# A change to a kernel

A Trainium2 kernel in raw Bass. Each change is traced through the code before it is run; then its result is given, and at the end why.

## The inputs

From the reference program:

~~~python
kernel_name = 'mk_xattn_ffn_d4_seqx_r4_b090d6'
~~~

The reference program's inputs, by name, type and shape:

~~~text
x: float32 [2, 1024, 256]
ctx_1024: float32 [2, 77, 256]
fside_Bx16xSxS2_0: float32 [2, 16, 1024, 77]
mask_Bx1xS2_ik0: int32 [2, 1, 77]
mask_Bx1xSxS2_bf0: bool [2, 1, 1024, 77]
L0_xattn_Wq: float32 [1024, 256]
L0_xattn_bq: float32 [1024]
L0_xattn_Wk: float32 [1024, 256]
L0_xattn_bk: float32 [1024]
L0_xattn_Wv: float32 [1024, 256]
L0_xattn_bv: float32 [1024]
L0_xattn_Wo: float32 [256, 1024]
L0_xattn_bo: float32 [256]
L0_ffn_W_in: float32 [256, 1024]
L0_ffn_b_in: float32 [1024]
L0_ffn_W_out: float32 [1024, 256]
L0_ffn_b_out: float32 [256]
L1_xattn_Wq: float32 [256, 256]
L1_xattn_Wk: float32 [256, 256]
L1_xattn_Wv: float32 [256, 256]
L1_xattn_Wo: float32 [256, 256]
L1_xattn_W1: float32 [1024, 256]
L1_xattn_b1: float32 [1024]
L1_xattn_W2: float32 [256, 1024]
L1_xattn_b2: float32 [256]
L1_xattn_g1: float32 [256]
L1_xattn_be1: float32 [256]
L1_xattn_g2: float32 [256]
L1_xattn_be2: float32 [256]
L1_ffn_ln1_g: float32 [256]
L1_ffn_ln1_b: float32 [256]
L1_ffn_w_qkv: float32 [256, 768]
L1_ffn_b_qkv: float32 [768]
L1_ffn_w_o: float32 [256, 256]
L1_ffn_b_o: float32 [256]
L1_ffn_ln2_g: float32 [256]
L1_ffn_ln2_b: float32 [256]
L1_ffn_gate_w: float32 [256, 8]
L1_ffn_gate_b: float32 [8]
L1_ffn_W1: float32 [8, 256, 1024]
L1_ffn_b1: float32 [8, 1024]
L1_ffn_W2: float32 [8, 1024, 256]
L1_ffn_b2: float32 [8, 256]
L2_ffn_Wg: float32 [256, 8]
L2_ffn_bg: float32 [8]
L2_ffn_W1: float32 [8, 256, 1024]
L2_ffn_b1: float32 [8, 1024]
L2_ffn_W2: float32 [8, 1024, 256]
L2_ffn_b2: float32 [8, 256]
L3_xattn_wq: float32 [256, 256]
L3_xattn_bq: float32 [256]
L3_xattn_wk: float32 [256, 256]
L3_xattn_bk: float32 [256]
L3_xattn_wv: float32 [256, 256]
L3_xattn_bv: float32 [256]
L3_xattn_wo: float32 [256, 256]
L3_xattn_bo: float32 [256]
L3_ffn_Wr: float32 [256, 8]
L3_ffn_br: float32 [8]
L3_ffn_W1: float32 [8, 256, 1024]
L3_ffn_W2: float32 [8, 1024, 256]
~~~

## The kernel

This version passes the check below. Parts that the changes do not touch are left out, as marked.

~~~python
from contextlib import ExitStack
import concourse.bass as bass
from concourse import mybir
ALU = mybir.AluOpType
ACT = mybir.ActivationFunctionType
F32 = mybir.dt.float32
BF16 = mybir.dt.bfloat16
I32 = mybir.dt.int32
U8 = mybir.dt.uint8
AX = mybir.AxisListType.X
P = 128
BATCH, SEQ, D = 2, 1024, 256
TOK = BATCH * SEQ
NT = TOK // P
KD = D // P
KEYS = 77
HEADS, DK = 16, 16
FF = 1024
FB = FF // P
EXPERTS = 8
CH = 512
NCH = TOK // CH
EPS = 1e-5
NEG = -1e9
SEM_RANGES = (range(140, 190), range(190, 240))
ROUND = 12582912.0
class Core:
    def __init__(self, nc, ctx, dram):
        self.nc, self.dram = nc, dram
        sb = lambda name, shape, dt=F32: ctx.enter_context(nc.sbuf_tensor(name, shape, dt))
        self.x = sb("x_resid", [P, NT, D])
        self.xn = sb("x_norm", [P, NT, D])
        self.xnT = sb("x_normT", [P, KD, TOK])
        self.ctxT = sb("ctxT_sb", [P, KD, BATCH * KEYS])
# ... lines 35 to 41 stand in the diff
        self.taken += 1
        return s
    def stage(self, ctx):
        self.side, self.taken = 1 - self.side, 0
        self.nc.gpsimd.sem_clear(SEM_RANGES[self.side])
        return ctx.enter_context(self.nc.Block())
def bcast(ap, n):
    return ap.unsqueeze(0).broadcast_to([n] + list(ap.shape))
def load_inputs(core):
    nc, dram = core.nc, core.dram
# ... lines 52 to 66 stand in the diff
def layer_norm(core, name, src, dst, dstT=None, gainT=None, shiftT=None, gain=None, shift=None, absmax=None):
    nc = core.nc
    with ExitStack() as ctx:
        sb = lambda n, shape, dt=F32: ctx.enter_context(nc.sbuf_tensor(f"{name}_{n}", shape, dt))
        sem = lambda n: core.semaphore(ctx, f"{name}_{n}")
        stats, moments = sb("stats", [P, NT, 6]), sb("moments", [P, NT, 2])
        std, rstd = sb("std", [P, NT]), sb("rstd", [P, NT])
        stats_done, moments_done, std_done, rstd_done = sem("stats"), sem("moments"), sem("std"), sem("rstd")
        tile_normed, transposed, evacuated, gains_in = sem("normed"), sem("transposed"), sem("evac"), sem("gains")
        affine_done = sem("affine")
        if gainT is not None:
            gT, sT = sb("gainT", [P, KD]), sb("shiftT", [P, KD])
        if gain is not None:
            g_bc, s_bc = sb("gain", [P, D]), sb("shift", [P, D])
        block = core.stage(ctx)
        @block.sync
        def _(sp):
            if gainT is not None:
                sp.dma_start(gT[:], gainT).then_inc(gains_in, 16)
                sp.dma_start(sT[:], shiftT).then_inc(gains_in, 16)
                sp.wait_ge(gains_in, 32)
            if gain is not None:
                sp.dma_start(g_bc[:], bcast(gain, P)).then_inc(gains_in, 16)
                sp.dma_start(s_bc[:], bcast(shift, P)).then_inc(gains_in, 16)
                sp.wait_ge(gains_in, 32)
# ... lines 92 to 140 left out
            def _(pe):
                for g in range(NCH):
                    pe.wait_ge(tile_normed, 4 * g + 4)
                    for k in range(KD):
                        for j in range(4):
                            mm = pe.transpose(core.ps[:, 2 * g + k, j * P:(j + 1) * P],
                                              dst[:, 4 * g + j, k * P:(k + 1) * P], core.ident[:])
                        mm.then_inc(transposed, 1)
# ... lines 149 to 153 left out
        block = core.stage(ctx)
        @block.tensor
        def _(pe):
            for g in range(NCH):
                for k in range(KD):
                    for j in range(4):
                        mm = pe.transpose(core.ps[:, 2 * g + k, j * P:(j + 1) * P],
                                          src[:, 4 * g + j, k * P:(k + 1) * P], core.ident[:])
                    mm.then_inc(transposed, 1)
        @block.vector
        def _(dve):
            for g in range(NCH):
                dve.wait_ge(transposed, 2 * g + 2)
                dve.tensor_copy(dstT[:, 1, g * CH:(g + 1) * CH], core.ps[:, 2 * g + 1, :]).then_inc(evacuated, 1)
        @block.scalar
        def _(act):
            for g in range(NCH):
                act.wait_ge(transposed, 2 * g + 1)
                act.copy(dstT[:, 0, g * CH:(g + 1) * CH], core.ps[:, 2 * g, :]).then_inc(evacuated, 1)
def query_softmax_attention(core):
    nc, dram, ps = core.nc, core.dram, core.ps
    W = BATCH * KEYS
    SCALE = 64 ** -0.5
    with ExitStack() as ctx:
        sb = lambda n, shape, dt=F32: ctx.enter_context(nc.sbuf_tensor(f"a0_{n}", shape, dt))
        sem = lambda n: core.semaphore(ctx, f"a0_{n}")
# ... lines 180 to 184 left out
        gT = sb("gT", [P, KD, W])
# ... lines 186 to 190 left out
        loaded, kv_mm, k_sb, v_sb, g_mm, g_sb = sem("loaded"), sem("kv_mm"), sem("k_sb"), sem("v_sb"), sem("g_mm"), sem("g_sb")
        s_mm, chain, bias_ready, exp_done, v_ready, y_mm, y_sb = (
            sem("s_mm"), sem("chain"), sem("bias"), sem("exp"), sem("v"), sem("y_mm"), sem("y_sb"))
        block = core.stage(ctx)
        @block.sync
        def _(sp):
            for dst, key, pat in ((wkT, "L0_WkT", "(k p) f -> p k f"), (wvT, "L0_WvT", "(k p) f -> p k f"),
                                  (wq, "L0_Wq", "(f p) d -> p f d"), (woT, "L0_WoT", "(f p) d -> p f d")):
                sp.dma_start(dst[:], dram[key].rearrange(pat, p=P)).then_inc(loaded, 16)
            for dst, key in ((bq, "L0_bq"), (bk, "L0_bk"), (bv, "L0_bv")):
                sp.dma_start(dst[:], dram[key]).then_inc(loaded, 16)
            sp.dma_start(bo[:], bcast(dram["L0_bo"], P)).then_inc(loaded, 16)
            sp.wait_ge(loaded, 128)
# ... lines 204 to 257 left out
            def link(ins):
                count[0] += 1
                ins.then_inc(chain, 1)
                dve.wait_ge(chain, count[0])
# ... lines 262 to 290 left out
    nc, dram, ps = core.nc, core.dram, core.ps
    with ExitStack() as ctx:
        sb = lambda n, shape, dt=F32: ctx.enter_context(nc.sbuf_tensor(f"q_{n}", shape, dt))
        sem = lambda n: core.semaphore(ctx, f"q_{n}")
# ... lines 295 to 302 left out
        loaded, chain, wq_done, wT_mm, wT_sb, xq_done = sem("loaded"), sem("chain"), sem("wq"), sem("wT_mm"), sem("wT_sb"), sem("xq")
        xT_mm, xT_sb, h_mm, h_sb, xred, hred, hmax_done, hq_done, y_mm, y_sb, scales_done = (
            sem("xT_mm"), sem("xT_sb"), sem("h_mm"), sem("h_sb"), sem("xred"), sem("hred"), sem("hmax"),
            sem("hq"), sem("y_mm"), sem("y_sb"), sem("scales"))
        block = core.stage(ctx)
        @block.sync
        def _(sp):
            sp.dma_start(w_inT[:], dram["L0_WinT"].rearrange("(f p) d -> p f d", p=P)).then_inc(loaded, 16)
            sp.dma_start(w_out[:], dram["L0_Wout"].rearrange("(f p) d -> p f d", p=P)).then_inc(loaded, 16)
            sp.dma_start(b_in[:], dram["L0_bin"]).then_inc(loaded, 16)
            sp.dma_start(b_out[:], bcast(dram["L0_bout"], P)).then_inc(loaded, 16)
            sp.wait_ge(loaded, 64)
        @block.gpsimd
        def _(pool):
            pool.partition_all_reduce(xs[:, 0:1], xmax[:, 0:1], P, bass.bass_isa.ReduceOp.max).then_inc(xred, 1)
            pool.wait_ge(hmax_done, FB * NCH + 1)
            pool.partition_all_reduce(hs[:, 0:1], hmax[:, 0:1], P, bass.bass_isa.ReduceOp.max).then_inc(hred, 1)
# ... lines 320 to 322 left out
            def link(ins):
                count[0] += 1
                ins.then_inc(chain, 1)
                dve.wait_ge(chain, count[0])
# ... lines 327 to 411 left out
        def _(act):
            act.wait_ge(scales_done, 1)
            act.wait_ge(loaded, 64)
            for n in range(FB * NCH):
                c, f = n // FB, n % FB
                act.wait_ge(h_mm, n + 1)
                act.activation(hid[:, f, c * CH:(c + 1) * CH], ps[:, n % 4, :], ACT.Gelu, bias=b_in[:, f:f + 1],
                               scale=scale[:, f:f + 1]).then_inc(h_sb, 1)
def headed_cross_attention(core, name, wqT, wkT, wvT, woT, out, bias=None, mask=None, bq=None, bk=None, bv=None):
    nc, dram, ps = core.nc, core.dram, core.ps
    W = BATCH * KEYS
    HW = 4 * KEYS
    with ExitStack() as ctx:
        sb = lambda n, shape, dt=F32: ctx.enter_context(nc.sbuf_tensor(f"{name}_{n}", shape, dt))
        sem = lambda n: core.semaphore(ctx, f"{name}_{n}")
# ... lines 427 to 434 left out
        rs, on, oT = sb("rs", [P, 2, HEADS]), sb("on", [P, 2, D]), sb("oT", [P, 2, KD, P])
# ... lines 436 to 441 left out
        loaded, bias_in = sem("loaded"), [sem(f"bias{i}") for i in range(3)]
        q_mm, q_sb, kv_mm, k_sb, kbd_done, v_sb, ones_done, limit_done = (
            sem("q_mm"), sem("q_sb"), sem("kv_mm"), sem("k_sb"), sem("kbd"), sem("v_sb"), sem("ones"), sem("limit"))
        s_mm, s_sb, chain, s_ready, exp_done, pT_mm, pT_sb, o_mm, o_sb, oT_mm, oT_sb, y_mm, y_sb = (
            sem(x) for x in ("s_mm", "s_sb", "chain", "s_ready", "exp", "pT_mm", "pT_sb", "o_mm", "o_sb", "oT_mm", "oT_sb", "y_mm", "y_sb"))
        loads = 5 + (3 if bq is not None else 0) + (1 if mask is not None else 0)
        block = core.stage(ctx)
# ... lines 449 to 466 left out
        def _(pool):
            pool.memset(vh[:, :, :, DK:DK + 1], 1.0).then_inc(ones_done, 1)
        @block.vector
        def _(dve):
            count = [0]
            def link(ins):
                count[0] += 1
                ins.then_inc(chain, 1)
                dve.wait_ge(chain, count[0])
# ... lines 476 to 497 left out
            def scores(t):
# ... lines 499 to 504 left out
                if bias is not None:
                    dve.wait_ge(bias_in[t % 3], 16 * (t // 3 + 1))
                    ins = dve.tensor_tensor(si, raw, bt[:, t % 3, :, :].rearrange("p (c h) k -> p c h k", c=4), ALU.add)
                else:
                    ins = dve.tensor_tensor(si, raw, bt[:, t, :].unsqueeze(1).unsqueeze(1).broadcast_to([P, 4, 4, KEYS]), ALU.min)
# ... lines 510 to 609 left out
def plain_cross_attention(core):
    nc, dram, ps = core.nc, core.dram, core.ps
    with ExitStack() as ctx:
        sb = lambda n, shape, dt=F32: ctx.enter_context(nc.sbuf_tensor(f"a2_{n}", shape, dt))
        sem = lambda n: core.semaphore(ctx, f"a2_{n}")
        ctx_sb = sb("ctx", [KEYS, BATCH, D])
# ... lines 616 to 619 left out
        loaded, s_mm, chain, s_ready, exp_done, rs_done, pT_mm, pT_sb, y_mm, y_sb = (
            sem(x) for x in ("loaded", "s_mm", "chain", "s_ready", "exp", "rs", "pT_mm", "pT_sb", "y_mm", "y_sb"))
        block = core.stage(ctx)
        PER = 4
        @block.sync
        def _(sp):
            sp.dma_start(ctx_sb[:], dram["ctx"].rearrange("b k d -> k b d")).then_inc(loaded, 16)
            sp.dma_start(mi[:], bcast(dram["mask_ik"], P)).then_inc(loaded, 16)
            sp.wait_ge(loaded, 32)
        @block.tensor
        def _(pe):
# ... lines 631 to 642 left out
            for t in range(NT):
                pe.wait_ge(pT_sb, t // 4 + 1)
                if t >= 4:
                    pe.wait_ge(y_sb, t - 3)
                pe.matmul(ps[:, t % 4, 0:D], pT[:, t, :], ctx_sb[:, t // 8, :], start=True, stop=True).then_inc(y_mm, 1)
        @block.scalar
        def _(act):
            for t in range(NT):
                act.wait_ge(s_ready, t // 8 + 1)
                act.activation(p[:, t, :], s[:, t, :], ACT.Exp, accum_out=sums[:, t:t + 1]).then_inc(exp_done, 1)
            for g in range(NT // 4):
                act.wait_ge(pT_mm, g + 1)
                act.copy(pT[:, 4 * g:4 * g + 4, :], ps[0:KEYS, 4 + g, :].rearrange("p (t n) -> p t n", n=P)).then_inc(pT_sb, 1)
        @block.vector
        def _(dve):
            count = [0]
            def link(ins):
                count[0] += 1
                ins.then_inc(chain, 1)
                dve.wait_ge(chain, count[0])
            dve.wait_ge(loaded, 32)
            link(dve.tensor_scalar(mf[:], mi[:], NEG, None, ALU.mult))
            for b in range(BATCH):
                dve.wait_ge(s_mm, 2 * b + 2)
                sb_ = s[:, 8 * b:8 * b + 8, :]
                for c in range(2):
                    link(dve.scalar_tensor_tensor(s[:, 8 * b + 4 * c:8 * b + 4 * c + 4, :],
                                                  ps[:, 2 * b + c, 0:PER * KEYS].rearrange("p (t k) -> p t k", k=KEYS),
                                                  D ** -0.5, mf[:, b, :].unsqueeze(1).broadcast_to([P, 4, KEYS]), ALU.mult, ALU.add))
                link(dve.tensor_reduce(mx[:, 8 * b:8 * b + 8], sb_, AX, ALU.max))
                dve.tensor_tensor(sb_, sb_, mx[:, 8 * b:8 * b + 8].unsqueeze(2).broadcast_to([P, 8, KEYS]), ALU.subtract).then_inc(s_ready, 1)
            dve.wait_ge(exp_done, NT)
            link(dve.reciprocal(rs[:], sums[:]))
            for t in range(NT):
# ... lines 677 to 683 stand in the diff
        sem = lambda n: core.semaphore(ctx, f"{name}_{n}")
        wg_sb, bg_sb, b2_sb = sb("wg", [P, KD, EXPERTS]), sb("bg", [P, EXPERTS]), sb("b2", [EXPERTS, D])
# ... lines 686 to 695 stand in the diff
        @block.sync
        def _(sp):
            sp.dma_start(wg_sb[:], wg.rearrange("(k p) e -> p k e", p=P)).then_inc(loaded, 16)
            sp.dma_start(bg_sb[:], bcast(bg, P)).then_inc(loaded, 16)
# ... lines 700 to 706 stand in the diff
            for t in range(NT):
                for k in range(KD):
# ... lines 709 to 716 stand in the diff
                mm.then_inc(wT_mm, 1)
                pe.wait_ge(wT_sb, 1)
                for t in range(NT):
                    if t >= 2:
                        pe.wait_ge(y_sb, t - 1)
                    pe.matmul(ps[:, 6 + t % 2, 0:D], ewT[:, t, :], b2_sb[:], start=True, stop=True).then_inc(y_mm, 1)
        @block.scalar
        def _(act):
            act.wait_ge(act_in, 1)
            if kind == "top2":
                act.activation(e2[:], m2[:], ACT.Exp).then_inc(act_out, 1)
            else:
                act.activation(t1[:], lg[:], ACT.Sigmoid).then_inc(act_out, 1)
        @block.vector
        def _(dve):
            count = [0]
            def link(ins):
                count[0] += 1
                ins.then_inc(chain, 1)
                dve.wait_ge(chain, count[0])
# ... lines 737 to 742 left out
            dve.wait_ge(loaded, 16 * loads)
# ... lines 744 to 746 left out
            if kind == "top2":
                first_best(lg, m1, t1)
                link(dve.scalar_tensor_tensor(lg[:], t1[:], -3e38, lg[:], ALU.mult, ALU.add))
                first_best(lg, m2, t2)
                dve.tensor_tensor(m2[:], m2[:], m1[:], ALU.subtract).then_inc(act_in, 1)
                dve.wait_ge(act_out, 1)
# ... lines 753 to 761 stand in the diff
                dve.scalar_tensor_tensor(w8[:], t1[:], 0.5, t1[:], ALU.is_gt, ALU.mult).then_inc(w_done, 1)
            else:
# ... lines 764 to 772 stand in the diff
                for t in range(NT):
                    dve.wait_ge(y_mm, t + 1)
                    dve.tensor_tensor(acc[:, t, :], acc[:, t, :], ps[:, 6 + t % 2, 0:D], ALU.add).then_inc(y_sb, 1)
def feed_forward(core, name, experts, w1, b1, w2, func, acc, ew=None):
    nc, dram, ps = core.nc, core.dram, core.ps
    with ExitStack() as ctx:
        sb = lambda n, shape, dt=F32: ctx.enter_context(nc.sbuf_tensor(f"{name}_{n}", shape, dt))
        sem = lambda n: core.semaphore(ctx, f"{name}_{n}")
        B = min(2, experts)
        w1_sb = [sb(f"w1_{u}", [P, KD, FF]) for u in range(B)]
        w2_sb = [sb(f"w2_{u}", [P, FB, D]) for u in range(B)]
        b1_sb = [sb(f"b1_{u}", [P, FB]) for u in range(B)]
        hid = sb("hid", [P, FB, CH])
        w_in = [sem(f"w_in{u}") for u in range(B)]
        w_free, h_mm, h_sb, y_mm, y_sb = sem("w_free"), sem("h_mm"), sem("h_sb"), sem("y_mm"), sem("y_sb")
        HB, YB = 4, 4
        LOADS = 48 if b1 is not None else 32
        block = core.stage(ctx)
        @block.sync
        def _(sp):
            with sp.Fori(0, experts // B) as i:
                for u in range(B):
                    e = i * B + u
                    sp.wait_ge(w_free, e + 1)
                    sp.dma_start(w1_sb[u][:], w1[bass.ds(e, 1)].rearrange("e (k p) f -> p (e k) f", p=P)).then_inc(w_in[u], 16)
                    sp.dma_start(w2_sb[u][:], w2[bass.ds(e, 1)].rearrange("e (f p) d -> p (e f) d", p=P)).then_inc(w_in[u], 16)
                    if b1 is not None:
                        sp.dma_start(b1_sb[u][:], b1[:, bass.ds(e, 1), :].rearrange("p e f -> p (e f)")).then_inc(w_in[u], 16)
        @block.tensor
        def _(pe):
            pe.sem_inc(w_free, B)
            with pe.Fori(0, experts // B) as i:
                for u in range(B):
                    e = i * B + u
                    pe.wait_ge(w_in[u], LOADS * i + LOADS)
                    for c in range(NCH):
# ... lines 809 to 815 left out
                        for t in range(4):
                            pe.wait_ge(y_sb, e * NT + (4 * c + t + 1))
# ... lines 818 to 820 left out
                            mm.then_inc(y_mm, 1)
                    pe.wait_ge(y_mm, e * NT + NT)
                    pe.sem_inc(w_free, 1)
        @block.scalar
        def _(act):
            act.sem_inc(h_sb, HB)
            with act.Fori(0, experts // B) as i:
                for u in range(B):
                    e = i * B + u
                    act.wait_ge(w_in[u], LOADS * i + LOADS)
                    for c in range(NCH):
                        for f in range(FB):
                            act.wait_ge(h_mm, e * (NCH * FB) + (c * FB + f + 1))
                            bias = b1_sb[u][:, f:f + 1] if b1 is not None else 0.0
                            act.activation(hid[:, f, :], ps[:, f % HB, :], func, bias=bias).then_inc(h_sb, 1)
        @block.vector
        def _(dve):
            dve.sem_inc(y_sb, YB)
            with dve.Fori(0, experts // B) as i:
                for u in range(B):
                    e = i * B + u
                    for t in range(NT):
                        dve.wait_ge(y_mm, e * NT + (t + 1))
                        y = ps[:, HB + t % 4, 0:D]
                        if ew is not None:
                            ins = dve.scalar_tensor_tensor(acc[:, t, :], y, ew[:, bass.ds(e, 1), t], acc[:, t, :], ALU.mult, ALU.add)
# ... lines 847 to 852 stand in the diff
def self_attention(core, acc):
    nc, dram, ps = core.nc, core.dram, core.ps
    KT = SEQ // P
    NP = BATCH * HEADS // 2
    with ExitStack() as ctx:
        sb = lambda n, shape, dt=F32: ctx.enter_context(nc.sbuf_tensor(f"sa_{n}", shape, dt))
        sem = lambda n: core.semaphore(ctx, f"sa_{n}")
# ... lines 860 to 862 left out
        on = sb("on", [P, NT, D])
        with ExitStack() as c2:
            sb2 = lambda n, shape, dt=F32: c2.enter_context(nc.sbuf_tensor(f"sp_{n}", shape, dt))
            sem2 = lambda n: core.semaphore(c2, f"sp_{n}")
# ... lines 867 to 871 left out
            loaded, mm_done, q_sb, chain, split, stored, v_mm, v_sb, ones = (
                sem2("loaded"), sem2("mm"), sem2("q_sb"), sem2("chain"), sem2("split"), [sem2("stored0"), sem2("stored1")], sem2("v_mm"), sem2("v_sb"), sem2("ones"))
# ... lines 874 to 907 left out
            def _(pool):
                pool.memset(vh[:, :, :, DK:DK + 1], 1.0).then_inc(ones, 1)
            @block.scalar
            def _(act):
                act.wait_ge(loaded, 48)
                for n in range(NQ):
                    j = n // NCH
                    act.wait_ge(mm_done, n + 1)
                    if n >= 2:
                        act.wait_ge(split, n - 1)
                    act.activation(q32[:, n % 2, :], ps[:, n % 4, :], ACT.Identity, bias=bqk[:, j:j + 1]).then_inc(q_sb, 1)
# ... lines 919 to 921 left out
                def link(ins):
                    count[0] += 1
                    ins.then_inc(chain, 1)
                    dve.wait_ge(chain, count[0])
# ... lines 926 to 939 left out
        with ExitStack() as c3:
# ... lines 941 to 958 left out
            def _(sp):
                def load_stack(s, u):
                    b, hp = s // (HEADS // 2), s % (HEADS // 2)
                    rows = lambda w_, i: parts[w_, i, hp * 2 * DK:(hp + 1) * 2 * DK, b * SEQ:(b + 1) * SEQ].rearrange("(h p) n -> p h n", p=DK)
# ... lines 963 to 977 left out
            def _(pool):
                for u in range(2):
                    pool.memset(ks[u][SR:SR + PARTS, :, :], 1.0).then_inc(ones_in, 1)
# ... lines 981 to 1049 left out
            def _(dve):
                count = [0]
                def link(ins):
                    count[0] += 1
                    ins.then_inc(chain, 1)
                    dve.wait_ge(chain, count[0])
# ... lines 1056 to 1075 left out
                def finish(s):
# ... lines 1077 to 1080 left out
                    for h in range(2):
                        dst = on[:, b * KT:(b + 1) * KT, (2 * hp + h) * DK:(2 * hp + h + 1) * DK].rearrange("p (g j) d -> p j g d", g=2)
                        ins = dve.tensor_tensor(dst, o[:, :, 2 * h:2 * h + 2, 0:DK],
# ... lines 1084 to 1095 left out
def token_projection(core, name, w, b, acc):
    nc, ps = core.nc, core.ps
    with ExitStack() as ctx:
        w_sb = ctx.enter_context(nc.sbuf_tensor(f"{name}_w", [P, KD, D], F32))
        b_sb = ctx.enter_context(nc.sbuf_tensor(f"{name}_b", [P, D], F32))
        loaded, bias_done, y_mm, y_sb = (core.semaphore(ctx, f"{name}_{n}") for n in ("loaded", "bias", "y_mm", "y_sb"))
        block = core.stage(ctx)
        @block.sync
        def _(sp):
            sp.dma_start(w_sb[:], w.rearrange("(k p) d -> p k d", p=P)).then_inc(loaded, 16)
            sp.dma_start(b_sb[:], bcast(b, P)).then_inc(loaded, 16)
            sp.wait_ge(loaded, 32)
        @block.tensor
        def _(pe):
            pe.wait_ge(loaded, 32)
            for t in range(NT):
                if t >= 4:
                    pe.wait_ge(y_sb, t - 3)
                for k in range(KD):
                    mm = pe.matmul(ps[:, t % 4, 0:D], core.xnT[:, k, t * P:(t + 1) * P], w_sb[:, k, :], start=(k == 0), stop=(k == KD - 1))
                mm.then_inc(y_mm, 1)
        @block.vector
        def _(dve):
            dve.wait_ge(loaded, 32)
            dve.tensor_tensor(acc[:], acc[:], b_sb[:].unsqueeze(1).broadcast_to([P, NT, D]), ALU.add).then_inc(bias_done, 1)
            dve.wait_ge(bias_done, 1)
            for t in range(NT):
                dve.wait_ge(y_mm, t + 1)
                dve.tensor_tensor(acc[:, t, :], acc[:, t, :], ps[:, t % 4, 0:D], ALU.add).then_inc(y_sb, 1)
def add_to(core, name, dst, src, row=None):
# ... lines 1126 to 1131 left out
        loaded = core.semaphore(ctx, f"{name}_loaded")
        block = core.stage(ctx)
        @block.sync
        def _(sp):
            if row is not None:
                sp.dma_start(row_sb[:], bcast(row, P)).then_inc(loaded, 16)
                sp.wait_ge(loaded, 16)
        @block.vector
        def _(dve):
            if row is not None:
                dve.wait_ge(loaded, 16)
            dve.tensor_tensor(dst[:], dst[:], src if row is not None else src[:], ALU.add).then_inc(done, 1)
def store_output(core):
    nc = core.nc
    with ExitStack() as ctx:
        stored = core.semaphore(ctx, "out_stored")
        block = core.stage(ctx)
        @block.sync
        def _(sp):
            sp.dma_start(core.dram["out"].rearrange("b (t p) d -> p (b t) d", p=P), core.x[:]).then_inc(stored, 16)
            sp.wait_ge(stored, 16)
def program(nc, dram, stages=range(1, 9)):
    with ExitStack() as ctx:
        core = Core(nc, ctx, dram)
        x, xn, xnT = core.x, core.xn, core.xnT
# ... lines 1157 to 1160 left out
        if 2 in stages:
            with nc.sbuf_tensor("xmax", [P, 1], F32) as xmax:
                layer_norm(core, "n1", x, xn, absmax=xmax)
                quantised_ffn(core, xmax)
        if 3 in stages:
            layer_norm(core, "n2", x, xn, xnT)
            headed_cross_attention(core, "a1", dram["L1_WqT"], dram["L1_WkT"], dram["L1_WvT"], dram["L1_WoT"], xn, bias=dram["bias"])
            with nc.sbuf_tensor("l1_h", [P, NT, D], F32) as h:
                layer_norm(core, "n3", xn, h, xnT, gainT=dram["L1_g1"], shiftT=dram["L1_be1"])
            add_to(core, "b2", xn, None, row=dram["L1_b2"])
            feed_forward(core, "f1", 1, dram["L1_W1T"], dram["L1_b1"], dram["L1_W2T"], ACT.Gelu, xn)
            layer_norm(core, "n4", xn, xn, gain=dram["L1_g2"], shift=dram["L1_be2"])
            add_to(core, "r1", x, xn)
        if 4 in stages:
            layer_norm(core, "n5", x, xn)
# ... lines 1176 to 1187 stand in the diff
        if 6 in stages:
            layer_norm(core, "n9", x, xn, xnT)
            with nc.sbuf_tensor("ew2", [P, EXPERTS, NT], F32) as ew:
                expert_weights(core, "g2", "threshold", dram["L2_Wg"], dram["L2_bg"], ew, dram["L2_b2"], x)
                feed_forward(core, "m2", EXPERTS, dram["L2_W1"], dram["L2_b1"], dram["L2_W2"], ACT.Relu, x, ew)
        if 7 in stages:
            layer_norm(core, "n10", x, xn, xnT)
            add_to(core, "bo3", x, None, row=dram["L3_bo"])
# ... lines 1196 to 1205 stand in the diff
    g = lambda n: np.asarray(inputs[n])
    t = lambda n: np.ascontiguousarray(np.swapaxes(np.asarray(inputs[n]), -1, -2))
    a = {}
    a["x"] = g("x")
    a["ctx"] = g("ctx_1024")
    a["ctxT"] = np.ascontiguousarray(g("ctx_1024").reshape(BATCH * KEYS, D).T)
# ... lines 1212 to 1240 left out
        a[n] = a[n].reshape(-1, P).T
    for n in ("L1_b1", "L1f_b1", "L2_b1"):
        a[n] = a[n].reshape(-1, FB, P).transpose(2, 0, 1)
    return {k: np.ascontiguousarray(v) for k, v in a.items()}
def constants():
    import numpy as np
# ... lines 1247 to 1255 stand in the diff
    import concourse.bacc as _bacc
    from concourse import mybir as _mybir
    from concourse.bass_utils import run_bass_kernel_spmd as _run
    nc = _bacc.Bacc("TRN2", target_bir_lowering=False, num_devices=1)
    arrays = {**laid_out(inputs), **constants()}
    dram = {n: nc.dram_tensor(n, a.shape, _mybir.dt.from_np(a.dtype), kind="ExternalInput").ap() for n, a in arrays.items()}
# ... lines 1262 to 1266 left out
~~~

## The check

Each version is built for the chip and then run in the instruction-level simulator with its race detector on. The run must end, and the outputs must be finite and agree with the reference within bounds. A version can fail by a data race, a semaphore race, a deadlock, NaN or inf, wrong values, a read of memory that it has not written, or a refusal by the build. The simulator fills memory that was never written with NaN and refuses most reads of bytes that still belong to an earlier tile.

## Change 1, to the kernel above

~~~diff
--- before.py
+++ after.py
@@ -35,7 +35,10 @@
         self.ident = sb("ident", [P, P])
         self.ident_bf = sb("ident_bf", [P, P], BF16)
         self.ps = ctx.enter_context(nc.psum_tensor("banks", [P, 8, CH], F32))
-        self.side, self.taken = 0, 0
+        self.side, self.taken, self.long = 0, 0, 240
+    def next_long_semaphore(self):
+        self.long += 1
+        return self.long - 1
     def semaphore(self, ctx, name):
         s = self.nc.alloc_semaphore(name=name, num=SEM_RANGES[self.side][self.taken])
         ctx.callback(self.nc.release_semaphore, s)
@@ -52,15 +55,22 @@
     with ExitStack() as ctx:
         loaded = core.semaphore(ctx, "in_loaded")
         ident_ready = core.semaphore(ctx, "in_ident")
+        zeros_ready, zeroed = core.semaphore(ctx, "in_zeros"), core.semaphore(ctx, "in_zeroed")
         block = core.stage(ctx)
         @block.sync
         def _(sp):
             sp.dma_start(core.x[:], dram["x"].rearrange("b (t p) d -> p (b t) d", p=P)).then_inc(loaded, 16)
             sp.dma_start(core.ident[:], dram["identity"]).then_inc(loaded, 16)
             sp.dma_start(core.ctxT[:], dram["ctxT"].rearrange("(k p) n -> p k n", p=P)).then_inc(loaded, 16)
+            sp.wait_ge(zeros_ready, 1)
+            all_rows = dram["scratch_rows"].rearrange("(n p) d -> p n d", p=P)
+            for n in range(0, all_rows.shape[1], 8):
+                sp.dma_start(all_rows[:, n:n + 8, :], core.xn[:, 0:8, :]).then_inc(zeroed, 16)
+            sp.wait_ge(zeroed, 16 * (all_rows.shape[1] // 8))
             sp.wait_ge(loaded, 48)
         @block.vector
         def _(dve):
+            dve.memset(core.xn[:, 0:8, :], 0.0).then_inc(zeros_ready, 1)
             dve.wait_ge(loaded, 48)
             dve.tensor_copy(core.ident_bf[:], core.ident[:]).then_inc(ident_ready, 1)
             dve.wait_ge(ident_ready, 1)
@@ -677,7 +687,15 @@
                 dve.wait_ge(y_mm, t + 1)
                 dve.scalar_tensor_tensor(core.x[:, t, :], ps[:, t % 4, 0:D], rs[:, t:t + 1], core.x[:, t, :],
                                          ALU.mult, ALU.add).then_inc(y_sb, 1)
-def expert_weights(core, name, kind, wg, bg, ew, b2, acc):
+class Routing:
+    def __init__(self, core, ctx, name, choices):
+        sb = lambda n, shape, dt=F32: ctx.enter_context(core.nc.sbuf_tensor(f"{name}_{n}", shape, dt))
+        self.choices = choices
+        self.slots = choices * NT + EXPERTS
+        self.place = sb("place", [P, choices, NT], I32)
+        self.weight = sb("weight", [P, choices, NT])
+        self.expert = sb("expert", [1, self.slots], I32)
+def expert_weights(core, name, kind, wg, bg, ew, b2, acc, routing=None):
     nc, dram, ps = core.nc, core.dram, core.ps
     with ExitStack() as ctx:
         sb = lambda n, shape, dt=F32: ctx.enter_context(nc.sbuf_tensor(f"{name}_{n}", shape, dt))
@@ -686,10 +704,24 @@
         rank = sb("rank", [P, EXPERTS])
         lg, t1, t2 = (sb(n, [P, NT, EXPERTS]) for n in ("lg", "t1", "t2"))
         m1, m2, r1, e2 = (sb(n, [P, NT]) for n in ("m1", "m2", "r1", "e2"))
-        w8, ewT = sb("w8", [P, NT, EXPERTS]), sb("ewT", [EXPERTS, NT, P])
+        w8 = sb("w8", [P, NT, EXPERTS])
+        if b2 is not None:
+            ewT = sb("ewT", [EXPERTS, NT, P])
+        if routing is not None:
+            before = sb("before", [P, P])
+            ones = sb("ones", [P, P])
+            chosen = sb("chosen", [P, NT, EXPERTS])
+            base = sb("base", [P, NT + 1, EXPERTS])
+            cum = [sb(f"cum{i}", [P, EXPERTS]) for i in range(2)]
+            start = sb("start", [P, EXPERTS])
+            pf = sb("pf", [P, NT])
+            slot_ids = sb("slot_ids", [1, routing.slots])
+            past = sb("past", [1, routing.slots, EXPERTS])
+            ef = sb("ef", [1, routing.slots])
+            chosen_done, rank_mm, place_done, rows_out = sem("chosen"), sem("rank_mm"), sem("place"), sem("rows_out")
         loaded, g_mm, chain, act_in, act_out, w_done, wT_mm, wT_sb, y_mm, y_sb = (
             sem(x) for x in ("loaded", "g_mm", "chain", "act_in", "act_out", "w", "wT_mm", "wT_sb", "y_mm", "y_sb"))
-        loads = 3 + (b2 is not None)
+        loads = 3 + (b2 is not None) + 2 * (routing is not None)
         block = core.stage(ctx)
         per_token = lambda v: v[:].unsqueeze(2).broadcast_to([P, NT, EXPERTS])
         per_expert = lambda v: v[:].unsqueeze(1).broadcast_to([P, NT, EXPERTS])
@@ -700,7 +732,20 @@
             sp.dma_start(rank[:], bcast(dram["rank"], P)).then_inc(loaded, 16)
             if b2 is not None:
                 sp.dma_start(b2_sb[:], b2).then_inc(loaded, 16)
+            if routing is not None:
+                sp.dma_start(before[:], dram["before"]).then_inc(loaded, 16)
+                sp.dma_start(slot_ids[:], dram["slot_ids"][0:routing.slots].unsqueeze(0)).then_inc(loaded, 16)
             sp.wait_ge(loaded, 16 * loads)
+        if routing is not None:
+            @block.gpsimd
+            def _(pool):
+                pool.memset(ones[:], 1.0).then_inc(chosen_done, 1)
+                for k in range(routing.choices):
+                    pool.wait_ge(place_done, k + 1)
+                    for t in range(NT):
+                        pool.indirect_dma_start(dram["scratch_rows"], bass.IndirectOffsetOnAxis(ap=routing.place[:, k, t:t + 1], axis=0),
+                                                core.xn[:, t, :], None, bounds_check=(routing.slots - 1) * P + P - 1).then_inc(rows_out, 16)
+                pool.wait_ge(rows_out, 16 * routing.choices * NT)
         @block.tensor
         def _(pe):
             pe.wait_ge(loaded, 16 * loads)
@@ -709,8 +754,13 @@
                     mm = pe.matmul(ps[:, 0, t * EXPERTS:(t + 1) * EXPERTS], core.xnT[:, k, t * P:(t + 1) * P], wg_sb[:, k, :],
                                    start=(k == 0), stop=(k == KD - 1))
             mm.then_inc(g_mm, 1)
+            if routing is not None:
+                pe.wait_ge(chosen_done, 2)
+                pe.matmul(ps[:, 5, 0:NT * EXPERTS], before[:], chosen[:].rearrange("p t e -> p (t e)"), start=True, stop=True)
+                pe.matmul(ps[:, 5, NT * EXPERTS:2 * NT * EXPERTS], ones[:], chosen[:].rearrange("p t e -> p (t e)"),
+                          start=True, stop=True).then_inc(rank_mm, 1)
             if b2 is not None:
-                pe.wait_ge(w_done, 2)
+                pe.wait_ge(w_done, 1)
                 for g in range(NT // 4):
                     for j in range(4):
                         mm = pe.transpose(ps[0:EXPERTS, 1 + g, j * P:(j + 1) * P], w8[:, 4 * g + j, :], core.ident[:])
@@ -753,9 +803,13 @@
                 link(dve.tensor_scalar(m1[:], e2[:], 1.0, None, ALU.add))
                 link(dve.reciprocal(m1[:], m1[:]))
                 link(dve.tensor_tensor(m2[:], e2[:], m1[:], ALU.mult))
-                link(dve.tensor_tensor(t1[:], t1[:], per_token(m1), ALU.mult))
-                link(dve.tensor_tensor(t2[:], t2[:], per_token(m2), ALU.mult))
-                dve.tensor_tensor(w8[:], t1[:], t2[:], ALU.add).then_inc(w_done, 1)
+                link(dve.tensor_tensor(chosen[:], t1[:], per_token(m1), ALU.mult))
+                link(dve.tensor_tensor(lg[:], t2[:], per_token(m2), ALU.mult))
+                dve.tensor_tensor(w8[:], chosen[:], lg[:], ALU.add).then_inc(w_done, 1)
+                link(dve.tensor_copy(routing.weight[:, 0, :], m1[:]))
+                link(dve.tensor_copy(routing.weight[:, 1, :], m2[:]))
+                dve.wait_ge(w_done, 1)
+                dve.tensor_tensor(chosen[:], t1[:], t2[:], ALU.add).then_inc(chosen_done, 1)
             elif kind == "threshold":
                 dve.sem_inc(act_in, 1)
                 dve.wait_ge(act_out, 1)
@@ -764,9 +818,39 @@
                 dve.sem_inc(act_in, 1)
                 dve.wait_ge(act_out, 1)
                 first_best(t1, m1, t2)
-                dve.tensor_tensor(w8[:], t2[:], per_token(m1), ALU.mult).then_inc(w_done, 1)
-            dve.wait_ge(w_done, 1)
-            dve.tensor_copy(ew[:].rearrange("p e t -> p t e"), w8[:]).then_inc(w_done, 1)
+                link(dve.tensor_copy(routing.weight[:, 0, :], m1[:]))
+                dve.tensor_copy(chosen[:], t2[:]).then_inc(chosen_done, 1)
+            if routing is not None:
+                link(dve.memset(base[:, 0, :], 0.0))
+                dve.wait_ge(rank_mm, 1)
+                counts = ps[:, 5, :].rearrange("p (i t e) -> p i t e", i=4, e=EXPERTS)
+                for t in range(NT):
+                    link(dve.tensor_tensor(base[:, t + 1, :], base[:, t, :], counts[:, 1, t, :], ALU.add))
+                link(dve.tensor_scalar(cum[0][:], base[:, NT, :], 1.0 / P, (P - 1) / P - 0.5 + 0.5 / P, ALU.mult, ALU.add))
+                link(dve.tensor_scalar(cum[0][:], cum[0][:], ROUND, ROUND, ALU.add, ALU.subtract))
+                link(dve.tensor_copy(start[:], cum[0][:]))
+                for i, n in enumerate((1, 2, 4)):
+                    a, b = cum[i % 2], cum[1 - i % 2]
+                    link(dve.tensor_copy(b[:, 0:n], a[:, 0:n]))
+                    link(dve.tensor_tensor(b[:, n:], a[:, n:], a[:, 0:EXPERTS - n], ALU.add))
+                ends = cum[1]
+                link(dve.tensor_tensor(start[:], ends[:], start[:], ALU.subtract))
+                link(dve.tensor_scalar(start[:], start[:], float(P), None, ALU.mult))
+                link(dve.tensor_tensor(base[:, 0:NT, :], base[:, 0:NT, :], counts[:, 0], ALU.add))
+                link(dve.tensor_tensor(base[:, 0:NT, :], base[:, 0:NT, :], per_expert(start), ALU.add))
+                for k, onehot in enumerate((t1, t2) if kind == "top2" else (t2,)):
+                    link(dve.tensor_tensor(onehot[:], onehot[:], base[:, 0:NT, :], ALU.mult))
+                    link(dve.tensor_reduce(pf[:], onehot[:], AX, ALU.add))
+                    dve.tensor_copy(routing.place[:, k, :], pf[:]).then_inc(place_done, 1)
+                    dve.wait_ge(place_done, k + 1)
+                link(dve.tensor_tensor(past[:], ends[0:1, :].unsqueeze(1).broadcast_to([1, routing.slots, EXPERTS]),
+                                       slot_ids[:].unsqueeze(2).broadcast_to([1, routing.slots, EXPERTS]), ALU.is_le))
+                link(dve.tensor_reduce(ef[:], past[:], AX, ALU.add))
+                link(dve.tensor_scalar(ef[:], ef[:], EXPERTS - 1.0, None, ALU.min))
+                link(dve.tensor_copy(routing.expert[:], ef[:]))
+            else:
+                dve.wait_ge(w_done, 1)
+                dve.tensor_copy(ew[:].rearrange("p e t -> p t e"), w8[:]).then_inc(w_done, 1)
             if b2 is not None:
                 dve.wait_ge(wT_mm, 1)
                 dve.tensor_copy(ewT[:].rearrange("e (g t) p -> e g (t p)", g=4), ps[0:EXPERTS, 1:5, :]).then_inc(wT_sb, 1)
@@ -847,6 +931,167 @@
                         else:
                             ins = dve.tensor_tensor(acc[:, t, :], acc[:, t, :], y, ALU.add)
                         ins.then_inc(y_sb, 1)
+def load_experts(core, ctx, name, w1, b1, w2):
+    nc = core.nc
+    sb = lambda n, shape: ctx.enter_context(nc.sbuf_tensor(f"{name}_{n}", shape, F32))
+    w1_sb, w2_sb = sb("w1", [P, EXPERTS, KD, FF]), sb("w2", [P, EXPERTS, FB, D])
+    b1_sb = sb("b1", [P, EXPERTS, FB]) if b1 is not None else None
+    arrived = nc.alloc_semaphore(name=f"{name}_experts_in", num=core.next_long_semaphore())
+    for e in range(EXPERTS):
+        nc.sync.dma_start(w1_sb[:, e, :, :], w1[e].rearrange("(k p) f -> p k f", p=P)).then_inc(arrived, 16)
+        nc.sync.dma_start(w2_sb[:, e, :, :], w2[e].rearrange("(f p) d -> p f d", p=P)).then_inc(arrived, 16)
+    if b1 is not None:
+        nc.sync.dma_start(b1_sb[:], b1).then_inc(arrived, 16)
+    return w1_sb, b1_sb, w2_sb, arrived, 16 * (2 * EXPERTS + (b1 is not None))
+def routed_feed_forward(core, name, experts, routing, func, acc, gT=None, sT=None):
+    nc, dram, ps = core.nc, core.dram, core.ps
+    w1_sb, b1_sb, w2_sb, experts_in, experts_all = experts
+    S = routing.slots
+    with ExitStack() as ctx:
+        sb = lambda n, shape, dt=F32: ctx.enter_context(nc.sbuf_tensor(f"{name}_{n}", shape, dt))
+        sem = lambda n: core.semaphore(ctx, f"{name}_{n}")
+        rows, rowsT = sb("rows", [P, 2, D]), sb("rowsT", [P, 2, KD, P])
+        h, hT = sb("h", [P, FF]), sb("hT", [P, FB, P])
+        y = sb("y", [P, 2, D])
+        bias = sb("bias", [P, FB])
+        if gT is not None:
+            g_sb, s_sb = sb("gT", [P, KD]), sb("sT", [P, KD])
+        rows_in, y_out = [sem("rows_in0"), sem("rows_in1")], [sem("y_out0"), sem("y_out1")]
+        loaded, rT_mm, rT_sb, h_mm, h_sb, hT_mm, hT_sb, y_mm, y_sb, bias_in = (
+            sem(n) for n in ("loaded", "rT_mm", "rT_sb", "h_mm", "h_sb", "hT_mm", "hT_sb", "y_mm", "y_sb", "bias"))
+        block = core.stage(ctx)
+        R_BANK, H_BANK, HT_BANK, Y_BANK = 0, 1, 3, 5
+        def each_tile(eng, step):
+            with eng.Fori(0, S // 2) as i:
+                for u in range(2):
+                    step(i * 2 + u, u)
+        @block.sync
+        def _(sp):
+            if gT is not None:
+                sp.dma_start(g_sb[:], gT).then_inc(loaded, 16)
+                sp.dma_start(s_sb[:], sT).then_inc(loaded, 16)
+                sp.wait_ge(loaded, 32)
+            def load(s, u):
+                sp.wait_ge(rT_mm, s + 1)
+                sp.dma_start(rows[:, u, :], dram["scratch_rows"].rearrange("(s p) d -> p s d", p=P)[:, bass.ds(s, 1), :]
+                             .rearrange("p s d -> p (s d)")).then_inc(rows_in[u], 16)
+            each_tile(sp, load)
+        @block.tensor
+        def _(pe):
+            expert_of = {}
+            def transpose_rows(s, u):
+                pe.wait_ge(rows_in[u], (s // 2) * 16 + 16 if isinstance(s, int) else (s - u) * 8 + 16)
+                pe.wait_ge(rT_sb, s + 1)
+                for k in range(KD):
+                    mm = pe.transpose(ps[:, R_BANK, k * P:(k + 1) * P], rows[:, u, k * P:(k + 1) * P], core.ident[:])
+                mm.then_inc(rT_mm, 1)
+            def first(s, u):
+                pe.wait_ge(rT_sb, s + 2)
+                pe.wait_ge(h_sb, s * 2 + 2)
+                e = pe.value_load(routing.expert[0:1, bass.ds(s, 1)], min_val=0, max_val=EXPERTS - 1)
+                for c in range(2):
+                    for k in range(KD):
+                        mm = pe.matmul(ps[:, H_BANK + c, :], rowsT[:, u, k, :], w1_sb[:, bass.ds(e, 1), k, c * CH:(c + 1) * CH],
+                                       start=(k == 0), stop=(k == KD - 1))
+                    mm.then_inc(h_mm, 1)
+            def turn(s, u):
+                for c in range(2):
+                    pe.wait_ge(h_sb, s * 2 + (c + 3))
+                    for j in range(4):
+                        f = 4 * c + j
+                        mm = pe.transpose(ps[:, HT_BANK + c, j * P:(j + 1) * P], h[:, f * P:(f + 1) * P], core.ident[:])
+                    mm.then_inc(hT_mm, 1)
+            def second(s, u):
+                pe.wait_ge(hT_sb, s * 2 + 3)
+                pe.wait_ge(y_sb, s + 2)
+                e = pe.value_load(routing.expert[0:1, bass.ds(s, 1)], min_val=0, max_val=EXPERTS - 1)
+                for f in range(FB):
+                    mm = pe.matmul(ps[:, Y_BANK, 0:D], hT[:, f, :], w2_sb[:, bass.ds(e, 1), f, :], start=(f == 0), stop=(f == FB - 1))
+                mm.then_inc(y_mm, 1)
+            pe.wait_ge(experts_in, experts_all)
+            pe.sem_inc(rT_mm, 2)
+            def step(s, u):
+                transpose_rows(s, u)
+                first(s, u)
+                turn(s, u)
+                second(s, u)
+            each_tile(pe, step)
+        @block.vector
+        def _(dve):
+            if gT is not None:
+                dve.wait_ge(loaded, 32)
+            dve.sem_inc(rT_sb, 1)
+            dve.sem_inc(h_sb, 2)
+            def step(s, u):
+                dve.wait_ge(rT_mm, s + 3)
+                if gT is not None:
+                    for k in range(KD):
+                        ins = dve.tensor_scalar(rowsT[:, u, k, :], ps[:, R_BANK, k * P:(k + 1) * P], g_sb[:, k:k + 1], s_sb[:, k:k + 1],
+                                                ALU.mult, ALU.add)
+                    ins.then_inc(rT_sb, 1)
+                else:
+                    dve.tensor_copy(rowsT[:, u, :, :].rearrange("p k n -> p (k n)"), ps[:, R_BANK, 0:D]).then_inc(rT_sb, 1)
+                if b1_sb is not None:
+                    e = dve.value_load(routing.expert[0:1, bass.ds(s, 1)], min_val=0, max_val=EXPERTS - 1)
+                    dve.wait_ge(hT_sb, s * 2 + 1)
+                    dve.tensor_scalar(bias[:], b1_sb[:, bass.ds(e, 1), :].rearrange("p e f -> p (e f)"), 0.0, None, ALU.add).then_inc(bias_in, 1)
+                for c in range(2):
+                    dve.wait_ge(h_mm, s * 2 + (c + 1))
+                    dve.tensor_copy(h[:, c * CH:(c + 1) * CH], ps[:, H_BANK + c, :]).then_inc(h_sb, 1)
+            each_tile(dve, step)
+        @block.scalar
+        def _(act):
+            act.sem_inc(y_sb, 2)
+            for u in range(2):
+                act.sem_inc(y_out[u], 16)
+            act.sem_inc(hT_sb, 1)
+            def step(s, u):
+                if b1_sb is not None:
+                    act.wait_ge(bias_in, s + 1)
+                for c in range(2):
+                    act.wait_ge(hT_mm, s * 2 + (c + 1))
+                    if b1_sb is not None:
+                        for j in range(4):
+                            f = 4 * c + j
+                            ins = act.activation(hT[:, f, :], ps[:, HT_BANK + c, j * P:(j + 1) * P], func, bias=bias[:, f:f + 1])
+                    else:
+                        ins = act.activation(hT[:, 4 * c:4 * c + 4, :].rearrange("p f n -> p (f n)"), ps[:, HT_BANK + c, :], func)
+                    ins.then_inc(hT_sb, 1)
+                act.wait_ge(y_mm, s + 1)
+                act.wait_ge(y_out[u], (s - u) * 8 + 16)
+                act.copy(y[:, u, :], ps[:, Y_BANK, 0:D]).then_inc(y_sb, 1)
+                act.wait_ge(y_sb, s + 3)
+                act.dma_start(dram["scratch_results"].rearrange("(s p) d -> p s d", p=P)[:, bass.ds(s, 1), :]
+                              .rearrange("p s d -> p (s d)"), y[:, u, :]).then_inc(y_out[u], 16)
+            each_tile(act, step)
+            for u in range(2):
+                act.wait_ge(y_out[u], 16 * (S // 2) + 16)
+    with ExitStack() as ctx:
+        sb = lambda n, shape, dt=F32: ctx.enter_context(nc.sbuf_tensor(f"{name}c_{n}", shape, dt))
+        R = 4
+        res = sb("res", [P, R, D])
+        res_in, added = [core.semaphore(ctx, f"{name}_res_in{i}") for i in range(R)], core.semaphore(ctx, f"{name}_added")
+        block = core.stage(ctx)
+        @block.gpsimd
+        def _(pool):
+            for t in range(NT):
+                for k in range(routing.choices):
+                    n = t * routing.choices + k
+                    if n >= R:
+                        pool.wait_ge(added, n - R + 1)
+                    pool.indirect_dma_start(res[:, n % R, :], None, dram["scratch_results"],
+                                            bass.IndirectOffsetOnAxis(ap=routing.place[:, k, t:t + 1], axis=0),
+                                            bounds_check=S * P - 1).then_inc(res_in[n % R], 16)
+        @block.vector
+        def _(dve):
+            for t in range(NT):
+                for k in range(routing.choices):
+                    n = t * routing.choices + k
+                    dve.wait_ge(res_in[n % R], 16 * (n // R + 1))
+                    if k:
+                        dve.wait_ge(added, n)
+                    dve.scalar_tensor_tensor(acc[:, t, :], res[:, n % R, :], routing.weight[:, k, t:t + 1], acc[:, t, :],
+                                             ALU.mult, ALU.add).then_inc(added, 1)
 PARTS = 3
 PROD = ((0, 0), (0, 1), (1, 0), (1, 1), (0, 2), (2, 0))
 SR = len(PROD) * DK
@@ -1176,12 +1421,13 @@
             with nc.sbuf_tensor("l1f_h", [P, NT, D], F32) as h:
                 layer_norm(core, "n6", xn, h, xnT, gainT=dram["L1f_ln1_g"], shiftT=dram["L1f_ln1_b"])
             self_attention(core, xn)
-            with nc.sbuf_tensor("l1f_h2", [P, NT, D], F32) as h:
-                layer_norm(core, "n7", xn, h, xnT, gainT=dram["L1f_ln2_g"], shiftT=dram["L1f_ln2_b"])
-            add_to(core, "r2", x, xn)
-            with nc.sbuf_tensor("ew1", [P, EXPERTS, NT], F32) as ew:
-                expert_weights(core, "g1", "top2", dram["L1f_gate_w"], dram["L1f_gate_b"], ew, dram["L1f_b2"], x)
-                feed_forward(core, "m1", EXPERTS, dram["L1f_W1"], dram["L1f_b1"], dram["L1f_W2"], ACT.Relu, x, ew)
+            with ExitStack() as layer:
+                experts = load_experts(core, layer, "e1", dram["L1f_W1"], dram["L1f_b1"], dram["L1f_W2"])
+                routing = Routing(core, layer, "r1", 2)
+                add_to(core, "r2", x, xn)
+                layer_norm(core, "n7", xn, xn, xnT, gainT=dram["L1f_ln2_g"], shiftT=dram["L1f_ln2_b"])
+                expert_weights(core, "g1", "top2", dram["L1f_gate_w"], dram["L1f_gate_b"], None, dram["L1f_b2"], x, routing)
+                routed_feed_forward(core, "m1", experts, routing, ACT.Relu, x, dram["L1f_ln2_g"], dram["L1f_ln2_b"])
         if 5 in stages:
             layer_norm(core, "n8", x, xn, xnT)
             plain_cross_attention(core)
@@ -1196,10 +1442,12 @@
             headed_cross_attention(core, "a3", dram["L3_wq"], dram["L3_wk"], dram["L3_wv"], dram["L3_wo"], x, mask=dram["mask_bf"],
                                    bq=dram["L3_bq"], bk=dram["L3_bk"], bv=dram["L3_bv"])
         if 8 in stages:
-            layer_norm(core, "n11", x, xn, xnT)
-            with nc.sbuf_tensor("ew3", [P, EXPERTS, NT], F32) as ew:
-                expert_weights(core, "g3", "top1", dram["L3_Wr"], dram["L3_br"], ew, None, x)
-                feed_forward(core, "m3", EXPERTS, dram["L3_W1"], None, dram["L3_W2"], ACT.Gelu, x, ew)
+            with ExitStack() as layer:
+                experts = load_experts(core, layer, "e3", dram["L3_W1"], None, dram["L3_W2"])
+                routing = Routing(core, layer, "r3", 1)
+                layer_norm(core, "n11", x, xn, xnT)
+                expert_weights(core, "g3", "top1", dram["L3_Wr"], dram["L3_br"], None, None, x, routing)
+                routed_feed_forward(core, "m3", experts, routing, ACT.Gelu, x)
         store_output(core)
 def laid_out(inputs):
     import numpy as np
@@ -1247,9 +1495,13 @@
     return {
         "identity": np.eye(P, dtype=np.float32),
         "head_of": (np.arange(P)[:, None] // DK == np.arange(8)[None]).astype(np.float32),
+        "before": np.triu(np.ones((P, P), np.float32), 1),
+        "slot_ids": np.arange(2 * NT + EXPERTS, dtype=np.float32),
         "rank": np.arange(EXPERTS, 0, -1).astype(np.float32),
     }
 def scratch(nc, dram):
+    dram["scratch_rows"] = nc.dram_tensor("scratch_rows", ((2 * NT + EXPERTS) * P, D), F32).ap()
+    dram["scratch_results"] = nc.dram_tensor("scratch_results", ((2 * NT + EXPERTS) * P, D), F32).ap()
     dram["scratch_parts"] = nc.dram_tensor("scratch_parts", (2, PARTS, D, TOK), BF16).ap()
     dram["scratch_max"] = nc.dram_tensor("scratch_max", (PARTS, BATCH * HEADS // 2, 2, SEQ), BF16).ap()
 def kernel(**inputs):
~~~

### Trace

**1. Hunks in order.**
- `Core`: `self.long = 240`, handing out semaphore numbers 240, 241.
- `load_inputs`: zeroes `core.xn[:, 0:8, :]` and DMAs it over `scratch_rows`; semaphores `zeros_ready`, `zeroed`.
- `Routing`: `place` I32 [128, choices, 16], `weight`, `expert` I32 [1, slots].
- `expert_weights`: new tiles, a gpsimd block of indirect scatters, two matmuls into bank 5, `w_done` wait 2 -> 1, DVE placement arithmetic.
- `load_experts`: all experts resident, DMAs outside any block.
- `routed_feed_forward`: banks 0 to 5, two blocks.
- `program`: stages 4 and 8 rewired. Constants `before`, `slot_ids`; DRAM `scratch_rows`, `scratch_results`, 5120 rows each.

**2. Zeroing.** `all_rows` is [128, 40, 256]; n = 0, 8, 16, 24, 32 gives five DMAs, and `zeroed` reaches 80 = 16 * (40 // 8). The memset increments `zeros_ready` before sync issues them, and sync waits for all 80. Every slot row is therefore written before any read, and `xn` is rewritten only in later stages.

**3. Space.** w1 is 8*2*1024*4 = 65536 bytes per partition and w2 is 8*8*256*4 = 65536. x, xn and xnT take 49152; ctxT and the identities take about 2000. With b1 and routing the sum is near 183000. The Trainium skill's SBUF page gives about 208 KiB usable (212992). `expert_weights` adds about 16 KiB (ewT 8192, past 1280) and the routed block about 14 KiB. Neither comes within 5 KiB of the limit.

**4. Expert loads.** Could these writes hit a live buffer? They are issued on sync after the previous stage's block. The storage reused belonged to closed stages. `arrived` is 240 or 241, outside both cleared ranges, so a later `sem_clear` does not touch it. The total is 16*17 = 272 in stage 4 and 256 in stage 8, and `pe.wait_ge(experts_in, experts_all)` waits for all of it. DVE reads `b1_sb` with no wait of its own, but only after `dve.wait_ge(rT_mm, s + 3)`. The third count comes from a PE transpose issued after that experts wait. Closed.

**5. n7 and r2.** `add_to(core, "r2", x, xn)` now precedes the norm, so x receives the same attention output as before. n7 then normalises xn in place; its inner lines are left out. The gain sits in xnT, as with the old h call, and scattered xn lacks it; `tensor_scalar(rowsT..., g_sb, s_sb, mult, add)` restores it per feature partition.

**6. Gate, top2.** `chosen` first holds t1*m1 and lg holds t2*m2; w8 is their sum and raises `w_done` to 1. DVE waits for that before overwriting `chosen` with t1+t2, so the write after read is ordered. `chosen_done` gets one from the Pool memset and one from DVE; PE waits 2, which needs both. PE needs `w_done` only at 1, because it reads w8. In stage 6 the later increment follows a read of w8 into `ew`, so the earlier PE start is harmless.

**7. Bank 5.** The two matmuls write columns 0:128 and 128:256, both start=True. The second clears bits but not data, by the skill's PSUM page, and neither group accumulates further. DVE reads bank 5 after `rank_mm` reaches 1. PE then uses banks 1 to 4, 6 and 7, so no collision. `before[j, i]` is 1 for j < i, so the result is the exclusive rank; the ones matmul gives tile totals on every partition. `counts` splits 512 as 4*16*8: index 0 is rank, index 1 is totals.

**8. Placement numbers.** The offset is 127/128 - 0.5 + 0.5/128 = 0.49609. n = 0 rounds to 0; n = 128 gives 1.496 -> 1; n = 129 gives 1.504 -> 2. This is a ceiling. Prefix steps 1, 2, 4 go cum0 -> cum1 -> cum0 -> cum1, so `ends = cum[1]` is right. `start` is (ends - tiles)*128. For top2, tiles total at most 32 + 8 = 40, for top1 at most 16 + 8 = 24, equal to `slots`. The expert of a slot is the count of `ends <= slot`, capped at 7. Dependent DVE steps are linked through `chain`, and `place` through `place_done`.

**9. Scatter.** Pool waits `place_done` k+1, then issues 16 scatters per choice. `rows_out` ends at 16*2*16 = 512 and only the total is awaited. Can two in-flight scatters write one row? Each (expert, rank) is unique, and the two choices of a token are different experts because lg is pushed down by -3e38, so the rows are distinct. The skill's warning about a repeated index is met. A detector that took each scatter as covering the whole tensor would object; nothing printed shows that.

**10. Routed loop, waits.** `rT_mm` begins at 2: load s=0 needs 1, s=1 needs 2, s=2 needs 3, which is tile 0 transposed, so `rows[0]` is free. `rows_in[u]` waits 16i+16 with one DMA in flight per semaphore. `rT_sb` begins at 1: the transpose of s needs s+1, bank 0 evacuated; `first` needs s+2, its own evacuation. `h_sb` begins at 2: `first(s)` needs 2s+2, both H banks free; `turn` needs 2s+3 and 2s+4, its own halves.

`hT_sb` begins at 1: `second(s)` needs 2s+3, both ACT halves. DVE needs 2s+1 before rewriting `bias`, so ACT has finished tile s-1. `y_sb` begins at 2: `second` needs s+2, bank 5 copied for tiles below s; ACT waits s+3 before its store. `y_out[u]` begins at 16 and the wait is 16i+16, so the earlier store from `y[:, u, :]` has landed. At s=39, i=19, the final wait is 16*20+16 = 336, reached by 20 stores plus the seed.

**11. Reuse of h, hT, rowsT.** DVE writes h for tile s after `h_mm` 2s+1; that matmul follows `turn(s-1)` on PE, and the TensorE page states matmuls complete in program order. ACT writes hT for s after `hT_mm` 2s+1, behind `second(s-1)`. rowsT[u] is rewritten after transpose s, behind `first(s-1)`. No cycle: for s=0 PE gets rows, DVE evacuates, DVE bias passes at `hT_sb` 1, then H, HT and Y follow.

**12. Operands.** `w1_sb[:, bass.ds(e, 1), k, ...]` is [128, 1, 512] against an output of [128, 512]: is that accepted? Element counts and the bank limit of 512 fp32 agree, but the code rearranges the unit dim away for DMA and DVE and not here. No printed line decides the builder's view; it remains a risk. `expert` was written in the previous block before each `value_load`. b1 is stored as [P, E, FB], matching `b1_sb`.

**13. Combine.** `res` has four slots; Pool at n=4 waits `added` 1, which is slot 0 consumed. At n=31 it waits 28. DVE waits `res_in[n % 4]` at 16*(n//4+1), and for k=1 `added` n, which orders the second add on the same acc tile. The index bound S*P-1 = 5119 (3071 for top1) fits the tensor. Every result slot was stored, so the gathered rows are defined.

**14. Stage 8.** Padding rows in `scratch_rows` hold finite leftovers from stage 4 or zeros. They are computed but never gathered. `b2` is None, so `ewT` is neither made nor used.

**15. Weighing.** No fault follows from the printed lines. The riskiest new accesses are the dynamically indexed scatters, closed by distinct `place` values and the wait on `rows_out`, and the `y` reuse, closed by `act.wait_ge(y_out[u], (s - u) * 8 + 16)`. Remaining doubt is the builder's view of the extra unit dim and the detector's view of the scatters. The forecast is a pass.

Verdict before the run: it passes the check (chance of passing: 75 in 100).

### Result

The version failed with a semaphore race.

~~~text
SemaphoreRace: Pool (I-10809) drains, which waits for semaphore $143 m1_res_in3 to reach 640, the software DGE's count for the DMAs it queued on it, but the semaphore is at 128 after being decremented or cleared without a dma_reset: on hardware Pool is still waiting (dma_reset the semaphore before clearing it).
~~~

## Trying a fix

The message says Pool's drain expects $143, now `m1_res_in3`, at 640, while the semaphore holds 128. In `expert_weights` the fourth semaphore taken is `rows_out`; in the combine block the fourth is `res_in[3]`. `stage` switches sides, and only the routed block lies between, so both are number 143. The scatters queued 16 * 2 * 16 = 512 on it; `core.stage` then ran `sem_clear`; the gathers queued 8 * 16 = 128. The software DGE's count kept both: 640. The change set this off by putting `indirect_dma_start` increments on recycled numbers. One repair is to reset that count whenever its semaphore is cleared. `stage` is the one place that also covers `g3` and `m3`, and later clears over the other `res_in` numbers.

~~~diff
--- before.py
+++ after.py
@@ -47,4 +47,5 @@
     def stage(self, ctx):
         self.side, self.taken = 1 - self.side, 0
+        self.nc.gpsimd.dma_reset(SEM_RANGES[self.side])
         self.nc.gpsimd.sem_clear(SEM_RANGES[self.side])
         return ctx.enter_context(self.nc.Block())
~~~

With `dma_reset` ahead of each clear, the gathers start from a count of 0 and the drain expects 128 on $143, which the semaphore reaches. The DMAs on the range have finished by then: Pool awaits `rows_out`, and DVE awaits every `res_in`. Waits and numbers stay as they are. The risks are the call's form, assumed to take the same range as `sem_clear`, and a fault in the later stages that this stop hid, stage 8 above all. Chance of passing: 80 in 100.

The patched version passed the check.

The run confirms that the count was the fault: with `dma_reset` taking the same range as `sem_clear`, nothing else in the version failed, stage 8 included (the patched version was not run on a chip). The patch cures the fault, because the DGE's count now restarts with the semaphore. It gives up no part of the change. Numbers from `next_long_semaphore` for `rows_out` and `res_in`, outside both cleared ranges, would be another place to mend.

## Why change 1 failed

The rule comes from the message: the software DGE keeps its own running count for a semaphore, and a clear without a `dma_reset` leaves that count standing, so by the message's account hardware would still be waiting. The bare `sem_clear` also stands in the passing kernel; there, no printed Pool code queues a DMA, so on the printed lines no such count outlived a clear.

The trace in hindsight. Step 13 stopped short: its counts are right, but it took "DVE waits `res_in[n % 4]` at 16*(n//4+1)" as enough and never asked which number `res_in[3]` gets. Step 9 had computed the total for `rows_out`. Step 4 had noted that `arrived` lies "outside both cleared ranges", but the same was not asked of `rows_out` and `res_in`, the new semaphores on Pool's queue.

The printed `SEM_RANGES[self.side][self.taken]`, the flip in `stage` and the order of the `sem(...)` calls show the reuse two stages on. That the clear leaves a DGE count behind comes from the message.

Step 15 therefore ranked the wrong risks, and its "The forecast is a pass" is the false conclusion: the wait on `rows_out` awaits the scatters but does not reset the DGE's count. The doubts of steps 9 and 12, over scatters and the unit dimension, did not turn out to be faults: the patched version passes with those lines unchanged. The waits recounted in steps 10 and 13 hold.

To carry over. When a change adds Pool-queued DMAs to a kernel that clears or decrements semaphores, work out each such semaphore's number across stages and check that none is cleared or decremented without a `dma_reset` before it.
